# A change to a kernel

A Trainium2 kernel in raw Bass. Each change is traced through the code before it is run; then its result is given, and at the end why.

## The inputs

From the reference program:

~~~python
kernel_name = 'mk_rec_standalone_d1_rec_r8_ec5f32'
_drawn_inputs = setup_inputs
def setup_inputs(seed: int=0):
    np.random.seed(seed)
    _w = jnp.asarray
    def _rec_inputs():
        import jax
        import jax.numpy as jnp
        _rk = jax.random.key(seed)
        r_x0 = jax.random.bernoulli(jax.random.fold_in(_rk, 1), 1e-05, (1024, 12500)).astype(jnp.float32)
        r_x1 = jax.random.bernoulli(jax.random.fold_in(_rk, 2), 2e-05, (1024, 6250)).astype(jnp.float32)
        r_x2 = jax.random.bernoulli(jax.random.fold_in(_rk, 3), 5e-05, (1024, 2500)).astype(jnp.float32)
        r_x3 = jax.random.bernoulli(jax.random.fold_in(_rk, 4), 0.0001, (1024, 1250)).astype(jnp.float32)
        r_x4 = jax.random.bernoulli(jax.random.fold_in(_rk, 5), 0.0002, (1024, 625)).astype(jnp.float32)
        r_x5 = jax.random.bernoulli(jax.random.fold_in(_rk, 6), 0.0005, (1024, 250)).astype(jnp.float32)
        r_x6 = jax.random.bernoulli(jax.random.fold_in(_rk, 7), 0.001, (1024, 1000)).astype(jnp.float32)
        r_x7 = jax.random.bernoulli(jax.random.fold_in(_rk, 8), 0.002, (1024, 500)).astype(jnp.float32)
        r_x8 = jax.random.bernoulli(jax.random.fold_in(_rk, 9), 0.005, (1024, 200)).astype(jnp.float32)
        r_x9 = jax.random.bernoulli(jax.random.fold_in(_rk, 10), 0.01, (1024, 100)).astype(jnp.float32)
        return (r_x0, r_x1, r_x2, r_x3, r_x4, r_x5, r_x6, r_x7, r_x8, r_x9)
    r_x0, r_x1, r_x2, r_x3, r_x4, r_x5, r_x6, r_x7, r_x8, r_x9 = _rec_inputs()
    def _L0_rec_setup():
        import jax, jax.numpy as jnp
        import numpy as np
        VOCABS = [12500, 6250, 2500, 1250, 625, 250, 1000, 500, 200, 100]
        BATCH = 1024
        EMB_DIM = 64
        key = jax.random.key(seed)
        inp = {}
        for i, v in enumerate(VOCABS):
            key, k_idx, k_w = jax.random.split(key, 3)
            idx = jax.random.randint(k_idx, (BATCH,), 0, v)
            inp[f'x{i}'] = jax.nn.one_hot(idx, v, dtype=jnp.float32)
            inp[f'w{i}'] = jax.random.normal(k_w, (v, EMB_DIM), dtype=jnp.float32) * 0.05
        return inp
    _L0_rec_all = _L0_rec_setup()
    _L0_rec_in = {k: v for k, v in _L0_rec_all.items() if k in ('w0', 'w1', 'w2', 'w3', 'w4', 'w5', 'w6', 'w7', 'w8', 'w9')}
    del _L0_rec_all
    return {'r_x0': r_x0, 'r_x1': r_x1, 'r_x2': r_x2, 'r_x3': r_x3, 'r_x4': r_x4, 'r_x5': r_x5, 'r_x6': r_x6, 'r_x7': r_x7, 'r_x8': r_x8, 'r_x9': r_x9, 'L0_rec_w0': _L0_rec_in['w0'], 'L0_rec_w1': _L0_rec_in['w1'], 'L0_rec_w2': _L0_rec_in['w2'], 'L0_rec_w3': _L0_rec_in['w3'], 'L0_rec_w4': _L0_rec_in['w4'], 'L0_rec_w5': _L0_rec_in['w5'], 'L0_rec_w6': _L0_rec_in['w6'], 'L0_rec_w7': _L0_rec_in['w7'], 'L0_rec_w8': _L0_rec_in['w8'], 'L0_rec_w9': _L0_rec_in['w9']}
def setup_inputs(seed=0):
    import zlib
    import numpy as np
    out = dict(_drawn_inputs(seed))
    spreads = {}
    factors = {}
    for name, (base, spread) in spreads.items():
        noise = np.random.default_rng([zlib.crc32(name.encode()), seed]).standard_normal(out[name].shape)
        drawn = base * np.exp(spread * noise) if base else spread * noise
        out[name] = jnp.asarray(drawn.astype(out[name].dtype))
    for name, factor in factors.items():
        out[name] = (out[name] * factor).astype(out[name].dtype)
    return out
~~~

## The kernel

This version passes the check below.

~~~python
from contextlib import ExitStack
import concourse.bass as bass
from concourse import mybir
ALU = mybir.AluOpType
ACT = mybir.ActivationFunctionType
F32 = mybir.dt.float32
F32R = mybir.dt.float32r
U32 = mybir.dt.uint32
U8 = mybir.dt.uint8
I32 = mybir.dt.int32
P = 128
D = 64
BATCH = 1024
NB = BATCH // P
HALF = BATCH // 2
VOCABS = [12500, 6250, 2500, 1250, 625, 250, 1000, 500, 200, 100]
NT = len(VOCABS)
TILES = [-(-v // P) for v in VOCABS]
TAIL = [-(-(v - P * (tiles - 1)) // 16) * 16 if tiles > 1 else P for v, tiles in zip(VOCABS, TILES)]
H = "halves"
FULL = [2, 2, 2, 2]
ORDER = [
    (8, [[1, 1]]),
    (9, [[1]]),
    (5, [[1, 1]]),
    (4, [[2, 2, 1]]),
    (7, [[2, 1, 1]]),
    (3, [[2, 2, 2], [2, 1, 1]]),
    (1, [FULL] * 6 + [[1]]),
    (6, [[2, 2, 2, 1, 1]]),
    (0, [FULL] * 12 + [[1, 1]]),
    (2, [FULL, [2, 1, 1, 1, 1], [1, 1, 1, 1, H]]),
]
LAST = ORDER[-1][0]
CHUNK = max(FULL)
GROUP = sum(FULL)
LOAD = 4
RING = 20
LANDS = 16
SETS = 5
WHOLES = 3
PAIRS = 4
AHEAD = 3
COPY_AFTER, TURN_AFTER, TAKE_AFTER = 1, 2, 4
PROBE = 1.0 + 2.0 ** -20
class Chunk:
    def __init__(self, k, table, tile, n, at, half=None):
        self.k, self.table, self.tile, self.n, self.at = k, table, tile, n, at
        self.halves = (0, 1) if half is None else (half,)
        self.first, self.width = (half or 0) * HALF, len(self.halves) * HALF
        self.tail = tile + n == TILES[table]
        self.group = self.count = None
class Load:
    def __init__(self, i, table, tile, n, first, width, at):
        self.i, self.table, self.tile, self.n, self.at = i, table, tile, n, at
        self.first, self.width, self.length = first, width, n * width
        self.tail = tile + n == TILES[table]
        self.land, self.turn = i % LANDS, i // LANDS
class Count:
    def __init__(self, c, loads, chunks):
        self.c, self.loads, self.chunks = c, loads, chunks
        self.at, self.length = loads[0].at, sum(load.length for load in loads)
        for chunk in chunks:
            chunk.count = self
class Group:
    def __init__(self, g, place, table, tile, sizes, k):
        self.g, self.place, self.table, self.tile = g, place, table, tile
        self.whole, self.pair = g % WHOLES, g % PAIRS
        self.chunks, at = [], 0
        for n in sizes:
            if n == H:
                n = 2
                for half in range(2):
                    self.chunks.append(Chunk(k + len(self.chunks), table, tile + at, n, at, half))
            else:
                self.chunks.append(Chunk(k + len(self.chunks), table, tile + at, n, at))
            at += n
        for chunk in self.chunks:
            chunk.group = self
        self.tiles, self.end = at, k + len(self.chunks)
        self.before = P - TAIL[table] if self.chunks[-1].tail and TILES[table] > 1 else 0
        self.loads = 1 + (self.tiles > 1) + 1 if self.before else 1
def plan():
    groups, k = [], 0
    for n, (table, lists) in enumerate(ORDER):
        tile = 0
        for sizes in lists:
            groups.append(Group(len(groups), n, table, tile, sizes, k))
            k, tile = groups[-1].end, tile + groups[-1].tiles
        assert tile == TILES[table] and lists[-1][-1] == (H if table == LAST else 1)
    return groups
GROUPS = plan()
CHUNKS = [chunk for group in GROUPS for chunk in group.chunks]
NGROUPS, NCHUNKS = len(GROUPS), len(CHUNKS)
def plan_counts():
    lists = []
    for group in GROUPS:
        joined = []
        for chunk in group.chunks:
            most = 2 if group.table == LAST else LOAD
            if joined and (chunk.tail and group.table != LAST or len(chunk.halves) == 1
                           or sum(c.n for c in joined) + chunk.n > most):
                lists.append(joined)
                joined = []
            joined.append(chunk)
        lists.append(joined)
    loads, counts, at = [], [], 0
    for chunks in lists:
        one = chunks[0]
        if len(one.halves) == 1:
            parts = [(one.tile + i, 1) for i in range(2)]
        elif one.table == LAST:
            parts = [(chunk.tile, chunk.n) for chunk in chunks]
        else:
            parts = [(one.tile, sum(chunk.n for chunk in chunks))]
        length = sum(n for _, n in parts) * one.width
        at = 0 if at + length > RING * BATCH else at
        own = []
        for tile, n in parts:
            own.append(Load(len(loads) + len(own), one.table, tile, n, one.first, one.width, at))
            at += own[-1].length
        counts.append(Count(len(counts), own, chunks))
        place = own[0].at
        for chunk in chunks:
            chunk.place, place = place, place + chunk.n * chunk.width
            chunk.load = max((load for load in own if load.at < place), key=lambda load: load.at)
        for load in own:
            load.count = counts[-1]
        loads += own
    for load in loads:
        had = [other.count for other in loads[:load.i] if other.land == load.land or
               other.at < load.at + load.length and load.at < other.at + other.length]
        load.free = max([count.c + 1 for count in had] + [0])
    return loads, counts
LOADS, COUNTS = plan_counts()
NCOUNTS = len(COUNTS)
BEGIN = [min(g.chunks[0].k for g in GROUPS if g.place == n) for n in range(NT)]
END = [max(g.end for g in GROUPS if g.place == n) for n in range(NT)]
W_LOADS = [sum(other.loads for other in GROUPS[:group.g + 1] if other.whole == group.whole)
           for group in GROUPS]
FLAG_MAX = P * sum(TILES) * BATCH
def due(k, after):
    return [n for n in range(NT - 1) if min(END[n] - 1 + after, NCHUNKS - 1) == k]
def rec_kernel(nc, xs, ws, out):
    x_dram = [x[0:P * (n - 1)].rearrange("(p t) b -> p (t b)", p=P) if n > 1 else None
              for n, x in zip(TILES, xs)]
    x_end = [x[max(P * (n - 2) + rows, 0):P * (n - 1) + rows] for n, rows, x in zip(TILES, TAIL, xs)]
    w_dram = [w.rearrange("(p t) d -> p (t d)", p=P) for w in ws]
    with ExitStack() as ctx:
        def sb(name, shape, dt):
            return ctx.enter_context(nc.sbuf_tensor(name, shape, dt))
        def sem(name):
            return ctx.enter_context(nc.semaphore(name))
        sums = ctx.enter_context(nc.psum_tensor("sums", [P, NB, 512], F32))
        x_ring = sb("x_ring", [P, RING * BATCH], F32)
        is_set = [sb(f"is_set{i}", [P, CHUNK * BATCH], F32R) for i in range(SETS)]
        is_one = [sb(f"is_one{i}", [P, LOAD * BATCH], U8) for i in range(2)]
        one_counts = sb("one_counts", [P, NCOUNTS + 1], F32)
        set_counts = sb("set_counts", [P, NCHUNKS], F32)
        one_sum = sb("one_sum", [P, 1], F32)
        set_sum = sb("set_sum", [P, 1], F32)
        odd_sum = sb("odd_sum", [P, 1], F32)
        inexact = sb("inexact", [P, 1], F32)
        minus_ones = sb("minus_ones", [P, 1], F32)
        odd_flag = sb("odd_flag", [1, 1], I32)
        ones = sb("ones", [P, 1], F32)
        identity = sb("identity", [P, P], F32)
        probe = sb("probe", [P, 1], F32)
        probe_high = sb("probe_high", [P, 1], F32R)
        whole = [sb(f"whole{i}", [P, 2, GROUP, D], F32) for i in range(WHOLES)]
        high = [sb(f"high{i}", [P, GROUP, 2 * D], F32R) for i in range(PAIRS)]
        low = [sb(f"low{i}", [P, GROUP, 2 * D], F32R) for i in range(PAIRS)]
        turned = [sb(f"turned{i}", [P, BATCH], F32) for i in range(2)]
        total = sb("total", [P, BATCH], F32)
        weight = sb("weight", [P, 1], F32)
        results = sb("results", [P, NT + 1, NB, D], F32)
        w_landed = [sem(f"w_landed{i}") for i in range(WHOLES)]
        x_landed = [sem(f"x_landed{s}") for s in range(LANDS)]
        x_multiplied = sem("x_multiplied")
        ones_counted = sem("ones_counted")
        set_counted = sem("set_counted")
        squared = sem("squared")
        high_ready = sem("high_ready")
        probe_ready = sem("probe_ready")
        parts_ready = sem("parts_ready")
        constants = sem("constants")
        unit_ready = sem("unit_ready")
        sums_copied = sem("sums_copied")
        sums_turned = sem("sums_turned")
        emb_copied = sem("emb_copied")
        added = sem("added")
        total_turned = sem("total_turned")
        total_weighted = sem("total_weighted")
        squared_sum = sem("squared_sum")
        fm_ready = sem("fm_ready")
        sums_counted = sem("sums_counted")
        odd_summed = sem("odd_summed")
        flag_ready = sem("flag_ready")
        stored = sem("stored")
        gx_landed = sem("gx_landed")
        gw_landed = sem("gw_landed")
        gz_landed = sem("gz_landed")
        gx_ready = sem("gx_ready")
        g_multiplied = sem("g_multiplied")
        g_added = sem("g_added")
        g_chain = sem("g_chain")
        g_done = sem("g_done")
        block = ctx.enter_context(nc.Block())
        def in_ring(at, length):
            return x_ring[:, at:at + length]
        def part_of(group, part):
            return part[group.pair][:, 0:group.tiles, :].rearrange("p t (m d) -> p m t d", m=2)
        def summing(n, half):
            return 2 * (n % 2) + half
        def turning(n):
            return sums[:, 4 + n % 2, :].rearrange("p (b d) -> p b d", d=D)
        turned_total = sums[:, 6:8, :].rearrange("p a (b m d) -> p (a b) m d", m=2, d=D)
        halves = (slice(0, NB // 2), slice(NB // 2, NB))
        half_squared = turned[NT % 2][:, 0:NB * D].rearrange("p (b d) -> p b d", d=D)
        g_total = in_ring(2 * BATCH, 2 * NB * D).rearrange("p (b m d) -> p b m d", m=2, d=D)
        g_weights = in_ring(4 * BATCH, 2 * D).rearrange("p (m d) -> p m d", m=2)
        @block.sync
        def _(sp):
            free = 0
            for load in LOADS:
                if load.free > free:
                    free = load.free
                    sp.wait_ge(ones_counted, free)
                    sp.wait_ge(set_counted, COUNTS[free - 1].chunks[-1].k + 1)
                at = load.tile * BATCH + load.first
                sp.dma_start(in_ring(load.at, load.length),
                             x_end[load.table][:, load.first:load.first + load.width] if load.tail else
                             x_dram[load.table][:, at:at + load.length]
                             ).then_inc(x_landed[load.land], 16)
            for n, (t, _) in enumerate(ORDER[:-1]):
                sp.wait_ge(emb_copied, n + 1)
                sp.dma_start(out[t + 1], results[:, t + 1, :, :]).then_inc(stored, 16)
            for half, blocks in enumerate(halves):
                sp.wait_ge(fm_ready, half + 1)
                sp.dma_start(out[0][:, blocks, :], results[:, 0, blocks, :]).then_inc(stored, 16)
            sp.wait_ge(flag_ready, 1)
            odd = sp.value_load(odd_flag[0:1, 0:1], min_val=0, max_val=FLAG_MAX)
            sp.wait_ge(stored, 16 * (NT + 2))
            with sp.If(odd != 0):
                base = zeros = 0
                for t in range(NT):
                    end, rows = TILES[t] - 1, TAIL[t]
                    if end:
                        with sp.Fori(0, end) as i:
                            sp.wait_ge(g_multiplied, base + i + 1)
                            sp.dma_start(in_ring(0, BATCH), x_dram[t][:, bass.ds(i * BATCH, BATCH)]
                                         ).then_inc(gx_landed, 16)
                            sp.dma_start(g_weights[:, 0, :], w_dram[t][:, bass.ds(i * D, D)]
                                         ).then_inc(gw_landed, 16)
                    sp.wait_ge(g_multiplied, base + end + 1)
                    sp.dma_start(in_ring(0, BATCH), x_end[t]).then_inc(gx_landed, 16)
                    w_end, before = w_dram[t][:, end * D:TILES[t] * D], P - rows if end else 0
                    if before:
                        sp.dma_start(g_weights[0:before, 0, :], w_end[rows:P]).then_inc(gz_landed, 16)
                        zeros += 1
                        sp.wait_ge(gz_landed, 16 * zeros)
                    sp.dma_start(g_weights[before:P, 0, :], w_end[0:P - before]).then_inc(gw_landed, 16)
                    base += TILES[t]
                sp.wait_ge(g_done, 1)
                for n in range(NT + 1):
                    sp.dma_start(out[n], results[:, n, :, :]).then_inc(stored, 16)
                sp.wait_ge(stored, 16 * (NT + 2) + 16 * (NT + 1))
        @block.scalar
        def _(act):
            def load_w(group):
                if group.g >= WHOLES:
                    act.wait_ge(parts_ready, group.g - WHOLES + 1)
                at, w, landed = group.tile * D, w_dram[group.table], w_landed[group.whole]
                straight = group.tiles - 1 if group.before else group.tiles
                if straight:
                    act.dma_start(whole[group.whole][:, 0, 0:straight, :], w[:, at:at + straight * D]
                                  ).then_inc(landed, 16)
                if group.before:
                    before, rows = group.before, P - group.before
                    end = whole[group.whole][:, 0, straight, :]
                    w_end = w[:, at + straight * D:at + group.tiles * D]
                    act.dma_start(end[before:P], w_end[0:rows]).then_inc(landed, 16)
                    act.dma_start(end[0:before], w_end[rows:P]).then_inc(landed, 16)
            def square(group):
                act.wait_ge(w_landed[group.whole], 16 * W_LOADS[group.g])
                w = whole[group.whole][:, :, 0:group.tiles, :]
                nc.scalar.activation(w[:, 1], w[:, 0], ACT.Square).then_inc(squared, 1)
            def count_set(chunk):
                for load in chunk.count.loads:
                    if load.i <= chunk.load.i and (load is chunk.load or len(chunk.halves) == 1):
                        act.wait_ge(x_landed[load.land], 16 * (load.turn + 1))
                if chunk.k >= SETS:
                    act.wait_ge(x_multiplied, chunk.k - SETS + 1)
                length = chunk.n * chunk.width
                nc.scalar.activation(
                    is_set[chunk.k % SETS][:, 0:length], in_ring(chunk.place, length).bitcast(U32),
                    ACT.Sign, accum_out=set_counts[:, chunk.k:chunk.k + 1]).then_inc(set_counted, 1)
            def copy_sums(n):
                act.wait_ge(x_multiplied, END[n])
                if n >= 2:
                    act.wait_ge(sums_turned, n - 1)
                    act.wait_ge(added, n - 1)
                at = summing(n, 0)
                nc.scalar.activation(turned[n % 2][:, :].rearrange("p (a b) -> p a b", a=2),
                                     sums[:, at:at + 2, :], ACT.Copy).then_inc(sums_copied, 1)
            def copy_emb(n, t):
                act.wait_ge(sums_turned, n + 1)
                nc.scalar.activation(results[:, t + 1, :, :], turning(n), ACT.Copy
                                     ).then_inc(emb_copied, 1)
            for group in GROUPS[:AHEAD]:
                load_w(group)
            act.wait_ge(constants, 8)
            for group in GROUPS[:AHEAD - 1]:
                square(group)
            for group in GROUPS:
                for c, chunk in enumerate(group.chunks):
                    count_set(chunk)
                    if c == min(1, len(group.chunks) - 1):
                        if group.g + AHEAD < NGROUPS:
                            load_w(GROUPS[group.g + AHEAD])
                    if c == min(2, len(group.chunks) - 1) and group.g + AHEAD - 1 < NGROUPS:
                        square(GROUPS[group.g + AHEAD - 1])
                    for n in due(chunk.k, COPY_AFTER):
                        copy_sums(n)
                    for n in due(chunk.k, TAKE_AFTER):
                        copy_emb(n, ORDER[n][0])
            n = NT - 1
            act.wait_ge(sums_turned, n)
            for half, blocks in enumerate(halves):
                act.wait_ge(added, n + half + 1)
                nc.scalar.activation(turned[n % 2][:, half * HALF:(half + 1) * HALF],
                                     sums[:, summing(n, half), :], ACT.Copy).then_inc(sums_copied, 1)
                act.wait_ge(total_turned, half + 1)
                nc.scalar.activation(half_squared[:, blocks, :], turned_total[:, blocks, 0, :], ACT.Square,
                                     scale=0.5).then_inc(squared_sum, 1)
            act.wait_ge(sums_turned, NT)
            nc.scalar.activation(results[:, LAST + 1, :, :], turning(n), ACT.Copy).then_inc(emb_copied, 1)
            act.wait_ge(emb_copied, NT)
            act.dma_start(out[LAST + 1], results[:, LAST + 1, :, :]).then_inc(stored, 16)
            act.wait_ge(odd_summed, 1)
            nc.scalar.activation(odd_flag[0:1, 0:1], sums[0:1, summing(NT - 2, 0), 0:1], ACT.Copy
                                 ).then_inc(flag_ready, 1)
        @block.gpsimd
        def _(pool):
            pool.wait_ge(constants, 8)
            nc.gpsimd.affine_select(identity[:, :], identity[:, :], [[-1, P]], ALU.is_equal, 0.0, base=0,
                                    channel_multiplier=1).then_inc(unit_ready, 1)
            nc.gpsimd.tensor_copy(probe_high[:, :], probe[:, :]).then_inc(probe_ready, 1)
            def weigh():
                pool.wait_ge(added, NT - 1)
                nc.gpsimd.tensor_scalar(total[:, :], total[:, :], weight[:, 0:1], None, ALU.mult
                                        ).then_inc(total_weighted, 1)
            adds_after = {}
            for n in range(NT - 1):
                ready = min(END[n] - 1 + COPY_AFTER, NCHUNKS - 1)
                at = min(CHUNKS[ready].group.g + AHEAD - 1, NGROUPS - 1)
                adds_after[at] = adds_after.get(at, []) + [n]
            for group in GROUPS:
                g = group.g
                w, upper = whole[group.whole][:, :, 0:group.tiles, :], part_of(group, high)
                pool.wait_ge(squared, g + 1)
                if g >= PAIRS:
                    pool.wait_ge(x_multiplied, GROUPS[g - PAIRS].end)
                nc.gpsimd.tensor_copy(upper, w).then_inc(high_ready, 1)
                pool.wait_ge(high_ready, g + 1)
                nc.gpsimd.tensor_tensor(part_of(group, low), w, upper.bitcast(F32),
                                        ALU.subtract).then_inc(parts_ready, 1)
                for n in adds_after.get(g, []):
                    pool.wait_ge(sums_copied, n + 1)
                    if n:
                        pool.wait_ge(added, n)
                        nc.gpsimd.tensor_tensor(total[:, :], total[:, :], turned[n % 2][:, :], ALU.add
                                                ).then_inc(added, 1)
                    else:
                        nc.gpsimd.tensor_copy(total[:, :], turned[n % 2][:, :]).then_inc(added, 1)
            weigh()
        @block.tensor
        def _(pe):
            def multiply(chunk):
                group, n = chunk.group, chunk.group.place
                pe.wait_ge(set_counted, chunk.k + 1)
                if chunk.k == BEGIN[n] and n >= 2:
                    pe.wait_ge(sums_copied, n - 1)
                x = is_set[chunk.k % SETS]
                for t in range(chunk.n):
                    for part in (low, high):
                        w = part[group.pair][:, chunk.at + t, :]
                        first = chunk.k == BEGIN[n] and t == 0 and part is low
                        for half in chunk.halves:
                            at = t * chunk.width + half * HALF - chunk.first
                            last = nc.tensor.matmul(sums[:, summing(n, half), :], w,
                                                    x[:, at:at + HALF], start=first, stop=False,
                                                    skip_group_check=True)
                last.then_inc(x_multiplied, 1)
            def turn(n, blocks):
                for b in range(blocks.start, blocks.stop):
                    last = nc.tensor.transpose(turning(n)[:, b, :], turned[n % 2][0:D, b * P:(b + 1) * P],
                                               identity[0:D, 0:D])
                return last
            pe.wait_ge(constants, 8)
            pe.wait_ge(unit_ready, 1)
            for group in GROUPS:
                pe.wait_ge(parts_ready, group.g + 1)
                for chunk in group.chunks:
                    multiply(chunk)
                    for n in due(chunk.k, TURN_AFTER):
                        pe.wait_ge(sums_copied, n + 1)
                        if n >= 2:
                            pe.wait_ge(emb_copied, n - 1)
                        turn(n, slice(0, NB)).then_inc(sums_turned, 1)
            n = NT - 1
            for half, blocks in enumerate(halves):
                pe.wait_ge(added, n + half + 1)
                for b in range(blocks.start, blocks.stop):
                    last = nc.tensor.transpose(turned_total[:, b, :, :], total[:, b * P:(b + 1) * P],
                                               identity[:, :])
                last.then_inc(total_turned, 1)
            pe.wait_ge(emb_copied, n - 1)
            for half, blocks in enumerate(halves):
                pe.wait_ge(sums_copied, n + half + 1)
                last = turn(n, blocks)
            last.then_inc(sums_turned, 1)
            pe.wait_ge(sums_counted, 4)
            flag = sums[0:1, summing(NT - 2, 0), 0:1]
            nc.tensor.matmul(flag, odd_sum[:, :], ones[:, 0:1], start=True, stop=False,
                             skip_group_check=True)
            nc.tensor.matmul(flag, inexact[:, :], ones[:, 0:1], start=False, stop=False,
                             skip_group_check=True)
            for half in range(2):
                pe.wait_ge(ones_counted, NCOUNTS + half)
                last = nc.tensor.matmul(flag, one_counts[:, NCOUNTS - 1 + half:NCOUNTS + half],
                                        minus_ones[:, :], start=False, stop=half == 1,
                                        skip_group_check=True)
            last.then_inc(odd_summed, 1)
            pe.wait_ge(flag_ready, 1)
            odd = pe.value_load(odd_flag[0:1, 0:1], min_val=0, max_val=FLAG_MAX)
            with pe.If(odd != 0):
                with pe.Fori(0, sum(TILES)) as i:
                    pe.wait_ge(gx_landed, 16 * (i + 1))
                    pe.wait_ge(gw_landed, 16 * (i + 1))
                    pe.wait_ge(gx_ready, 2 * (i + 1))
                    for b in range(NB):
                        block_b = slice(b * P, (b + 1) * P)
                        nc.tensor.matmul(sums[:, b, 0:D], in_ring(0, BATCH)[:, block_b],
                                         g_weights[:, 0, :], start=True, stop=True,
                                         skip_group_check=True)
                        last = nc.tensor.matmul(sums[:, b, D:2 * D], in_ring(BATCH, BATCH)[:, block_b],
                                                g_weights[:, 1, :], start=False, stop=True,
                                                skip_group_check=True)
                    last.then_inc(g_multiplied, 1)
        @block.vector
        def _(dve):
            nc.vector.memset(ones[:, :], 1.0).then_inc(constants, 1)
            nc.vector.memset(identity[:, :], 1.0).then_inc(constants, 1)
            nc.vector.memset(minus_ones[:, :], -1.0).then_inc(constants, 1)
            nc.vector.memset(probe[:, :], PROBE).then_inc(constants, 1)
            nc.vector.memset(weight[0:D, :], 1.0).then_inc(constants, 1)
            nc.vector.memset(weight[D:, :], 0.5).then_inc(constants, 1)
            nc.vector.memset(one_counts[:, :], 0.0).then_inc(constants, 1)
            nc.vector.memset(set_counts[:, :], 0.0).then_inc(constants, 1)
            dve.wait_ge(constants, 8)
            def count_ones(at, length, c):
                if c >= 2:
                    dve.wait_ge(ones_counted, c - 1)
                nc.vector.tensor_scalar(
                    is_one[c % 2][:, 0:length], in_ring(at, length), 1.0, None, ALU.is_equal, ALU.add,
                    accum_out=one_counts[:, c:c + 1]).then_inc(ones_counted, 1)
            dve.wait_ge(probe_ready, 1)
            nc.vector.tensor_scalar(inexact[:, :], probe_high[:, :].bitcast(F32), 1.0, None, ALU.not_equal
                                    ).then_inc(sums_counted, 1)
            for count in COUNTS[:-1]:
                for load in count.loads:
                    dve.wait_ge(x_landed[load.land], 16 * (load.turn + 1))
                count_ones(count.at, count.length, count.c)
            n = NT - 1
            dve.wait_ge(total_weighted, 1)
            for half in range(2):
                dve.wait_ge(x_multiplied, NCHUNKS - 1 + half)
                at = slice(half * HALF, (half + 1) * HALF)
                nc.vector.scalar_tensor_tensor(out=total[:, at], in0=sums[:, summing(n, half), :],
                                               scalar=weight[:, 0:1], in1=total[:, at], op0=ALU.mult,
                                               op1=ALU.add).then_inc(added, 1)
                if half == 0:
                    dve.wait_ge(ones_counted, NCOUNTS - 1)
                    nc.vector.tensor_reduce(one_sum[:, :], one_counts[:, 0:NCOUNTS - 1],
                                            mybir.AxisListType.X, ALU.add).then_inc(sums_counted, 1)
            dve.wait_ge(set_counted, NCHUNKS)
            nc.vector.tensor_reduce(set_sum[:, :], set_counts[:, :], mybir.AxisListType.X, ALU.add
                                    ).then_inc(sums_counted, 1)
            dve.wait_ge(sums_counted, 3)
            nc.vector.tensor_tensor(odd_sum[:, :], set_sum[:, :], one_sum[:, :], ALU.subtract
                                    ).then_inc(sums_counted, 1)
            final = COUNTS[-1]
            for load in final.loads:
                dve.wait_ge(x_landed[load.land], 16 * (load.turn + 1))
            part = final.length // 2
            count_ones(final.at, part, NCOUNTS - 1)
            for half, blocks in enumerate(halves):
                dve.wait_ge(squared_sum, half + 1)
                nc.vector.scalar_tensor_tensor(out=results[:, 0, blocks, :], in0=half_squared[:, blocks, :],
                                               scalar=2.0, in1=turned_total[:, blocks, 1, :],
                                               op0=ALU.mult, op1=ALU.subtract).then_inc(fm_ready, 1)
            count_ones(final.at + part, part, NCOUNTS)
            dve.wait_ge(flag_ready, 1)
            odd = dve.value_load(odd_flag[0:1, 0:1], min_val=0, max_val=FLAG_MAX)
            with dve.If(odd != 0):
                steps = [0]
                def g_link(ins):
                    ins.then_inc(g_chain, 1)
                    steps[0] += 1
                    dve.wait_ge(g_chain, steps[0])
                emb_sum, q_total, fm = g_total[:, :, 0, :], g_total[:, :, 1, :], results[:, 0, :, :]
                dve.wait_ge(stored, 16 * (NT + 2))
                nc.vector.nop().then_inc(g_multiplied, 1)
                g_link(nc.vector.memset(g_total[:, :, :, :], 0.0))
                base = 0
                for t in range(NT):
                    emb = results[:, t + 1, :, :]
                    g_link(nc.vector.memset(emb, 0.0))
                    def add_tile(i):
                        dve.wait_ge(gx_landed, 16 * (base + i + 1))
                        dve.wait_ge(gw_landed, 16 * (base + i + 1))
                        x, w = in_ring(0, BATCH), g_weights[:, 0, :]
                        nc.vector.tensor_tensor(in_ring(BATCH, BATCH), x, x, ALU.mult
                                                ).then_inc(gx_ready, 1)
                        nc.vector.tensor_tensor(g_weights[:, 1, :], w, w, ALU.mult).then_inc(gx_ready, 1)
                        dve.wait_ge(g_multiplied, base + i + 2)
                        nc.vector.tensor_tensor(emb, emb, sums[:, :, 0:D], ALU.add)
                        nc.vector.tensor_tensor(q_total, q_total, sums[:, :, D:2 * D], ALU.add
                                                ).then_inc(g_added, 1)
                        dve.wait_ge(g_added, base + i + 1)
                    if TILES[t] > 1:
                        with dve.Fori(0, TILES[t] - 1) as i:
                            add_tile(i)
                    add_tile(TILES[t] - 1)
                    base += TILES[t]
                    g_link(nc.vector.tensor_tensor(emb_sum, emb_sum, emb, ALU.add))
                g_link(nc.vector.tensor_tensor(fm, emb_sum, emb_sum, ALU.mult))
                g_link(nc.vector.tensor_tensor(fm, fm, q_total, ALU.subtract))
                nc.vector.tensor_scalar(fm, fm, 0.5, None, ALU.mult).then_inc(g_done, 1)
def kernel(**inputs):
    import numpy as _np
    import concourse.bacc as _bacc
    from concourse.bass_utils import run_bass_kernel_spmd as _run
    nc = _bacc.Bacc("TRN2", target_bir_lowering=False, num_devices=1)
    arrays, xs, ws = {}, [], []
    for i, (tiles, rows) in enumerate(zip(TILES, TAIL)):
        x, w = _np.asarray(inputs[f"r_x{i}"]), _np.asarray(inputs[f"L0_rec_w{i}"])
        full = P * (tiles - 1)
        x = _np.pad(x.T, ((0, full + rows - VOCABS[i]), (0, 0)))
        w = _np.pad(w, ((0, full + P - VOCABS[i]), (0, 0)))
        w = _np.concatenate([w[:full].reshape(P, tiles - 1, D), w[full:].reshape(P, 1, D)], 1)
        for name, a, aps in ((f"in_x{i}_dram", x, xs), (f"in_w{i}_dram", w.reshape(P * tiles, D), ws)):
            a = _np.ascontiguousarray(a)
            arrays[name] = a
            aps.append(nc.dram_tensor(name, a.shape, F32, kind="ExternalInput").ap())
    out = nc.dram_tensor("out_0_dram", (NT + 1, P, NB, D), F32, kind="ExternalOutput").ap()
    rec_kernel(nc, xs, ws, out)
    r = _run(nc, [arrays], core_ids=[0])
    got = r.results[0]["out_0_dram"]
    return _np.ascontiguousarray(got.transpose(2, 1, 0, 3).reshape(BATCH, (NT + 1) * D))
~~~

## The check

Each version is built for the chip and then run in the instruction-level simulator with its race detector on. The run must end, and the outputs must be finite and agree with the reference within bounds. A version can fail by a data race, a semaphore race, a deadlock, NaN or inf, wrong values, a read of memory that it has not written, or a refusal by the build. The simulator fills memory that was never written with NaN and refuses most reads of bytes that still belong to an earlier tile.

## Change 1, to the kernel above

~~~diff
--- before.py
+++ after.py
@@ -7,6 +7,7 @@
 F32R = mybir.dt.float32r
 U32 = mybir.dt.uint32
 U8 = mybir.dt.uint8
+BF16 = mybir.dt.bfloat16
 I32 = mybir.dt.int32
 P = 128
 D = 64
@@ -71,14 +72,14 @@
             if n == H:
                 n = 2
                 for half in range(2):
-                    self.chunks.append(Chunk(k + len(self.chunks), table, tile + at, n, at, half))
+                    self.chunks.append(Chunk(k + len(self.chunks), table, tile + at, 1, at, half))
             else:
                 self.chunks.append(Chunk(k + len(self.chunks), table, tile + at, n, at))
             at += n
         for chunk in self.chunks:
             chunk.group = self
         self.tiles, self.end = at, k + len(self.chunks)
-        self.before = P - TAIL[table] if self.chunks[-1].tail and TILES[table] > 1 else 0
+        self.before = P - TAIL[table] if tile + at == TILES[table] > 1 else 0
         self.loads = 1 + (self.tiles > 1) + 1 if self.before else 1
 def plan():
     groups, k = [], 0
@@ -98,8 +99,8 @@
         joined = []
         for chunk in group.chunks:
             most = 2 if group.table == LAST else LOAD
-            if joined and (chunk.tail and group.table != LAST or len(chunk.halves) == 1
-                           or sum(c.n for c in joined) + chunk.n > most):
+            if joined and (chunk.tail or sum(c.n for c in joined) + chunk.n > most or
+                           len(chunk.halves) < len(joined[0].halves)):
                 lists.append(joined)
                 joined = []
             joined.append(chunk)
@@ -108,17 +109,19 @@
     for chunks in lists:
         one = chunks[0]
         if len(one.halves) == 1:
-            parts = [(one.tile + i, 1) for i in range(2)]
+            parts = [(one.tile, 1), (one.tile + 1, 1)]
         elif one.table == LAST:
             parts = [(chunk.tile, chunk.n) for chunk in chunks]
         else:
             parts = [(one.tile, sum(chunk.n for chunk in chunks))]
-        length = sum(n for _, n in parts) * one.width
+        length = sum(n for _, n in parts) * BATCH
         at = 0 if at + length > RING * BATCH else at
         own = []
-        for tile, n in parts:
-            own.append(Load(len(loads) + len(own), one.table, tile, n, one.first, one.width, at))
-            at += own[-1].length
+        for first in range(0, BATCH, one.width):
+            for i, (tile, n) in enumerate(parts):
+                here = at + first + sum(m for _, m in parts[:i]) * BATCH
+                own.append(Load(len(loads) + len(own), one.table, tile, n, first, one.width, here))
+        at += length
         counts.append(Count(len(counts), own, chunks))
         place = own[0].at
         for chunk in chunks:
@@ -127,12 +130,14 @@
         for load in own:
             load.count = counts[-1]
         loads += own
+    counts[-1].loads.sort(key=lambda load: load.at)
     for load in loads:
         had = [other.count for other in loads[:load.i] if other.land == load.land or
                other.at < load.at + load.length and load.at < other.at + other.length]
         load.free = max([count.c + 1 for count in had] + [0])
     return loads, counts
 LOADS, COUNTS = plan_counts()
+FINAL = COUNTS.pop()
 NCOUNTS = len(COUNTS)
 BEGIN = [min(g.chunks[0].k for g in GROUPS if g.place == n) for n in range(NT)]
 END = [max(g.end for g in GROUPS if g.place == n) for n in range(NT)]
@@ -155,13 +160,14 @@
         x_ring = sb("x_ring", [P, RING * BATCH], F32)
         is_set = [sb(f"is_set{i}", [P, CHUNK * BATCH], F32R) for i in range(SETS)]
         is_one = [sb(f"is_one{i}", [P, LOAD * BATCH], U8) for i in range(2)]
-        one_counts = sb("one_counts", [P, NCOUNTS + 1], F32)
-        set_counts = sb("set_counts", [P, NCHUNKS], F32)
+        one_counts = sb("one_counts", [P, NCOUNTS], F32)
+        set_counts = sb("set_counts", [P, NCHUNKS + 1], F32)
         one_sum = sb("one_sum", [P, 1], F32)
         set_sum = sb("set_sum", [P, 1], F32)
         odd_sum = sb("odd_sum", [P, 1], F32)
         inexact = sb("inexact", [P, 1], F32)
-        minus_ones = sb("minus_ones", [P, 1], F32)
+        minus_ones = sb("minus_ones", [P, 1], BF16)
+        flag_sum = sb("flag_sum", [1, 1], F32)
         odd_flag = sb("odd_flag", [1, 1], I32)
         ones = sb("ones", [P, 1], F32)
         identity = sb("identity", [P, P], F32)
@@ -194,6 +200,10 @@
         squared_sum = sem("squared_sum")
         fm_ready = sem("fm_ready")
         sums_counted = sem("sums_counted")
+        pieces_ready = sem("pieces_ready")
+        half_multiplied = sem("half_multiplied")
+        masked = sem("masked")
+        flag_added = sem("flag_added")
         odd_summed = sem("odd_summed")
         flag_ready = sem("flag_ready")
         stored = sem("stored")
@@ -208,6 +218,8 @@
         block = ctx.enter_context(nc.Block())
         def in_ring(at, length):
             return x_ring[:, at:at + length]
+        def upper(words):
+            return words.bitcast(BF16).rearrange("p (e h) -> p e h", h=2)[:, :, 1]
         def part_of(group, part):
             return part[group.pair][:, 0:group.tiles, :].rearrange("p t (m d) -> p m t d", m=2)
         def summing(n, half):
@@ -215,6 +227,10 @@
         def turning(n):
             return sums[:, 4 + n % 2, :].rearrange("p (b d) -> p b d", d=D)
         turned_total = sums[:, 6:8, :].rearrange("p a (b m d) -> p (a b) m d", m=2, d=D)
+        last_ones = is_one[NCOUNTS % 2][:, :].bitcast(BF16)
+        flag_terms = turned[(NT - 1) % 2][0:1, 0:HALF]
+        pieces = results[:, 0, :, :].rearrange("p b d -> p (b d)")[:, 0:6 * D].rearrange(
+            "p (i e) -> p i e", i=3)
         halves = (slice(0, NB // 2), slice(NB // 2, NB))
         half_squared = turned[NT % 2][:, 0:NB * D].rearrange("p (b d) -> p b d", d=D)
         g_total = in_ring(2 * BATCH, 2 * NB * D).rearrange("p (b m d) -> p b m d", m=2, d=D)
@@ -286,9 +302,7 @@
                 w = whole[group.whole][:, :, 0:group.tiles, :]
                 nc.scalar.activation(w[:, 1], w[:, 0], ACT.Square).then_inc(squared, 1)
             def count_set(chunk):
-                for load in chunk.count.loads:
-                    if load.i <= chunk.load.i and (load is chunk.load or len(chunk.halves) == 1):
-                        act.wait_ge(x_landed[load.land], 16 * (load.turn + 1))
+                act.wait_ge(x_landed[chunk.load.land], 16 * (chunk.load.turn + 1))
                 if chunk.k >= SETS:
                     act.wait_ge(x_multiplied, chunk.k - SETS + 1)
                 length = chunk.n * chunk.width
@@ -324,6 +338,12 @@
                         copy_sums(n)
                     for n in due(chunk.k, TAKE_AFTER):
                         copy_emb(n, ORDER[n][0])
+            for load in FINAL.loads[2:]:
+                act.wait_ge(x_landed[load.land], 16 * (load.turn + 1))
+            act.wait_ge(x_multiplied, NCHUNKS - SETS + 1)
+            nc.scalar.activation(is_set[NCHUNKS % SETS][:, 0:BATCH],
+                                 in_ring(FINAL.at + BATCH, BATCH).bitcast(U32), ACT.Sign,
+                                 accum_out=set_counts[:, NCHUNKS:]).then_inc(set_counted, 1)
             n = NT - 1
             act.wait_ge(sums_turned, n)
             for half, blocks in enumerate(halves):
@@ -338,8 +358,10 @@
             act.wait_ge(emb_copied, NT)
             act.dma_start(out[LAST + 1], results[:, LAST + 1, :, :]).then_inc(stored, 16)
             act.wait_ge(odd_summed, 1)
-            nc.scalar.activation(odd_flag[0:1, 0:1], sums[0:1, summing(NT - 2, 0), 0:1], ACT.Copy
-                                 ).then_inc(flag_ready, 1)
+            nc.scalar.activation(flag_terms, sums[0:1, summing(NT - 2, 0), :], ACT.Copy,
+                                 accum_out=flag_sum[:, :]).then_inc(flag_added, 1)
+            act.wait_ge(flag_added, 1)
+            nc.scalar.activation(odd_flag[:, :], flag_sum[:, :], ACT.Copy).then_inc(flag_ready, 1)
         @block.gpsimd
         def _(pool):
             pool.wait_ge(constants, 8)
@@ -357,14 +379,23 @@
                 adds_after[at] = adds_after.get(at, []) + [n]
             for group in GROUPS:
                 g = group.g
-                w, upper = whole[group.whole][:, :, 0:group.tiles, :], part_of(group, high)
+                w, first = whole[group.whole][:, :, 0:group.tiles, :], part_of(group, high)
                 pool.wait_ge(squared, g + 1)
                 if g >= PAIRS:
                     pool.wait_ge(x_multiplied, GROUPS[g - PAIRS].end)
-                nc.gpsimd.tensor_copy(upper, w).then_inc(high_ready, 1)
+                if g == NGROUPS - 1:
+                    nc.gpsimd.tensor_copy(pieces[:, 0, :].rearrange("p (m d) -> p m d", m=2),
+                                          whole[group.whole][:, :, group.tiles - 1, :]
+                                          ).then_inc(pieces_ready, 1)
+                nc.gpsimd.tensor_copy(first, w).then_inc(high_ready, 1)
                 pool.wait_ge(high_ready, g + 1)
-                nc.gpsimd.tensor_tensor(part_of(group, low), w, upper.bitcast(F32),
+                nc.gpsimd.tensor_tensor(part_of(group, low), w, first.bitcast(F32),
                                         ALU.subtract).then_inc(parts_ready, 1)
+                if g == NGROUPS - 1:
+                    for i in range(2):
+                        pool.wait_ge(pieces_ready, i + 1)
+                        nc.gpsimd.tensor_tensor(pieces[:, i + 1, :], pieces[:, i, :], upper(pieces[:, i, :]),
+                                                ALU.subtract).then_inc(pieces_ready, 1)
                 for n in adds_after.get(g, []):
                     pool.wait_ge(sums_copied, n + 1)
                     if n:
@@ -374,6 +405,13 @@
                     else:
                         nc.gpsimd.tensor_copy(total[:, :], turned[n % 2][:, :]).then_inc(added, 1)
             weigh()
+            for half in range(2):
+                for load in FINAL.loads[2 * half:2 * half + 2]:
+                    pool.wait_ge(x_landed[load.land], 16 * (load.turn + 1))
+                pool.wait_ge(ones_counted, NCOUNTS - 1)
+                nc.gpsimd.tensor_scalar(last_ones[:, half * BATCH:(half + 1) * BATCH],
+                                        in_ring(FINAL.at + half * BATCH, BATCH), 1.0, None, ALU.is_equal
+                                        ).then_inc(masked, 1)
         @block.tensor
         def _(pe):
             def multiply(chunk):
@@ -392,6 +430,15 @@
                                                     x[:, at:at + HALF], start=first, stop=False,
                                                     skip_group_check=True)
                 last.then_inc(x_multiplied, 1)
+            def multiply_last(half):
+                load = FINAL.loads[2 + half]
+                pe.wait_ge(x_landed[load.land], 16 * (load.turn + 1))
+                pe.wait_ge(pieces_ready, 3)
+                for i in range(3):
+                    last = nc.tensor.matmul(sums[:, summing(NT - 1, half), :], upper(pieces[:, i, :]),
+                                            upper(in_ring(load.at, HALF)), start=False, stop=False,
+                                            skip_group_check=True)
+                return last
             def turn(n, blocks):
                 for b in range(blocks.start, blocks.stop):
                     last = nc.tensor.transpose(turning(n)[:, b, :], turned[n % 2][0:D, b * P:(b + 1) * P],
@@ -402,6 +449,9 @@
             for group in GROUPS:
                 pe.wait_ge(parts_ready, group.g + 1)
                 for chunk in group.chunks:
+                    if chunk.k == NCHUNKS - 1:
+                        multiply_last(0).then_inc(half_multiplied, 1)
+                        multiply_last(1)
                     multiply(chunk)
                     for n in due(chunk.k, TURN_AFTER):
                         pe.wait_ge(sums_copied, n + 1)
@@ -420,18 +470,16 @@
                 pe.wait_ge(sums_copied, n + half + 1)
                 last = turn(n, blocks)
             last.then_inc(sums_turned, 1)
+            flag = sums[0:1, summing(NT - 2, 0), :]
+            for i in range(4):
+                pe.wait_ge(masked, i // 2 + 1)
+                nc.tensor.matmul(flag, minus_ones[:, :], last_ones[:, i * HALF:(i + 1) * HALF], start=i == 0,
+                                 stop=False, skip_group_check=True)
             pe.wait_ge(sums_counted, 4)
-            flag = sums[0:1, summing(NT - 2, 0), 0:1]
-            nc.tensor.matmul(flag, odd_sum[:, :], ones[:, 0:1], start=True, stop=False,
+            nc.tensor.matmul(flag[:, 0:1], inexact[:, :], ones[:, 0:1], start=False, stop=False,
                              skip_group_check=True)
-            nc.tensor.matmul(flag, inexact[:, :], ones[:, 0:1], start=False, stop=False,
-                             skip_group_check=True)
-            for half in range(2):
-                pe.wait_ge(ones_counted, NCOUNTS + half)
-                last = nc.tensor.matmul(flag, one_counts[:, NCOUNTS - 1 + half:NCOUNTS + half],
-                                        minus_ones[:, :], start=False, stop=half == 1,
-                                        skip_group_check=True)
-            last.then_inc(odd_summed, 1)
+            nc.tensor.matmul(flag[:, 0:1], odd_sum[:, :], ones[:, 0:1], start=False, stop=True,
+                             skip_group_check=True).then_inc(odd_summed, 1)
             pe.wait_ge(flag_ready, 1)
             odd = pe.value_load(odd_flag[0:1, 0:1], min_val=0, max_val=FLAG_MAX)
             with pe.If(odd != 0):
@@ -468,39 +516,36 @@
             dve.wait_ge(probe_ready, 1)
             nc.vector.tensor_scalar(inexact[:, :], probe_high[:, :].bitcast(F32), 1.0, None, ALU.not_equal
                                     ).then_inc(sums_counted, 1)
-            for count in COUNTS[:-1]:
+            for count in COUNTS:
                 for load in count.loads:
                     dve.wait_ge(x_landed[load.land], 16 * (load.turn + 1))
                 count_ones(count.at, count.length, count.c)
             n = NT - 1
             dve.wait_ge(total_weighted, 1)
             for half in range(2):
-                dve.wait_ge(x_multiplied, NCHUNKS - 1 + half)
+                if half == 0:
+                    dve.wait_ge(half_multiplied, 1)
+                else:
+                    dve.wait_ge(x_multiplied, NCHUNKS)
                 at = slice(half * HALF, (half + 1) * HALF)
                 nc.vector.scalar_tensor_tensor(out=total[:, at], in0=sums[:, summing(n, half), :],
                                                scalar=weight[:, 0:1], in1=total[:, at], op0=ALU.mult,
                                                op1=ALU.add).then_inc(added, 1)
                 if half == 0:
-                    dve.wait_ge(ones_counted, NCOUNTS - 1)
-                    nc.vector.tensor_reduce(one_sum[:, :], one_counts[:, 0:NCOUNTS - 1],
-                                            mybir.AxisListType.X, ALU.add).then_inc(sums_counted, 1)
-            dve.wait_ge(set_counted, NCHUNKS)
+                    dve.wait_ge(ones_counted, NCOUNTS)
+                    nc.vector.tensor_reduce(one_sum[:, :], one_counts[:, :], mybir.AxisListType.X, ALU.add
+                                            ).then_inc(sums_counted, 1)
+            dve.wait_ge(set_counted, NCHUNKS + 1)
             nc.vector.tensor_reduce(set_sum[:, :], set_counts[:, :], mybir.AxisListType.X, ALU.add
                                     ).then_inc(sums_counted, 1)
             dve.wait_ge(sums_counted, 3)
             nc.vector.tensor_tensor(odd_sum[:, :], set_sum[:, :], one_sum[:, :], ALU.subtract
                                     ).then_inc(sums_counted, 1)
-            final = COUNTS[-1]
-            for load in final.loads:
-                dve.wait_ge(x_landed[load.land], 16 * (load.turn + 1))
-            part = final.length // 2
-            count_ones(final.at, part, NCOUNTS - 1)
             for half, blocks in enumerate(halves):
                 dve.wait_ge(squared_sum, half + 1)
                 nc.vector.scalar_tensor_tensor(out=results[:, 0, blocks, :], in0=half_squared[:, blocks, :],
                                                scalar=2.0, in1=turned_total[:, blocks, 1, :],
                                                op0=ALU.mult, op1=ALU.subtract).then_inc(fm_ready, 1)
-            count_ones(final.at + part, part, NCOUNTS)
             dve.wait_ge(flag_ready, 1)
             odd = dve.value_load(odd_flag[0:1, 0:1], min_val=0, max_val=FLAG_MAX)
             with dve.If(odd != 0):
~~~

### Trace

1. The hunks in order.
- `BF16` is added. Half chunks get n=1 (first tile of the last pair only). `before` is now decided by the group's end.
- `plan_counts`: split rule, `parts`, length in BATCH, loads emitted by half. The last count's loads are sorted by `at`, then popped as `FINAL`.
- `one_counts` loses a column and `set_counts` gains one; `minus_ones` becomes bf16; `flag_sum` and four semaphores are added.
- Helper `upper`; views `last_ones` (in `is_one`), `flag_terms` (in `turned[1]`), `pieces` (in `results[:,0]`).
- ACT: `count_set` waits on one load; an extra Sign over the last tile; a two-step flag.
- Pool: pieces, then `is_equal` masks. PE: `multiply_last`, flag matmuls over 512 columns. DVE: final counts removed, waits changed.

2. Last table planning. Table 2 has 20 tiles: FULL=8, `[2,1,1,1,1]`=6, `[1,1,1,1,H]`=4+2=6. The H chunks have tile=18, n=1, at=4, halves 0 and 1. `tail = tile+n == 20` gives 19, false, so `chunk.tail` never holds in table 2. `before`: `tile + at == TILES[table] > 1` is 14+6=20; `tile` is the Group argument (the inner chunks use `tile + at` without rebinding). `TAIL[2]`: 2500-2432=68, rounded to 80; before=48. The assertion on H still holds. For other tables the new form equals the old.

3. Count lists. Joining half 0 onto the preceding join: the last group's 1s join as [1,1],[1,1]; half 0 meets sum 2+1>2, so it splits. Half 1 then: `chunk.tail` false, sum 1+1=2 not >2, halves equal, so both join. `one.width`=512, `parts`=[(18,1),(19,1)], length=2*1024. Loads: first=0: tile 18 at `at`, tile 19 at `at+1024`; first=512: tile 18 at `at+512`, tile 19 at `at+1536`. Each length 512. For other lists width is 1024, one pass, `here` as before. Tail loads: non-last tables split on `chunk.tail`, unchanged.

4. Chunk places: `place` = own[0].at = A; half 0 at A, half 1 at A+512. `chunk.load` is the load with greatest `at` < end: half 0, end A+512: candidate A only (A+512 is not less). Half 1, end A+1024: A+512. So one load each suffices for `count_set`. For other chunks a count with several loads occurs in table 2 only, whose chunks each match one load; fine.

5. Sort: FINAL.loads = [18h0, 18h1, 19h0, 19h1] by `at`. The sort follows `loads += own`, so `loads` order and `i` remain. `loads` emission order is 18h0, 19h0, 18h1, 19h1. `load.free`: `had` may include `count.c+1`; could a load be freed by FINAL itself? Lands are i%16, and four consecutive loads do not collide; no overlap. So free ≤ NCOUNTS, and `COUNTS[free-1]` exists. The sync wait on `ones_counted` ≤ NCOUNTS, produced by DVE; `set_counted` ≥ chunk.k+1 as before.

6. Overwrites in the ring: earlier readers are `count_ones` and Sign, both waited for. FINAL bytes are the last loaded, so nothing overwrites them before the guarded path. There sync writes `in_ring(0,...)` after `flag_ready` and `stored`; FINAL readers all precede `flag_ready` (masks via `masked`, then PE, then ACT; Sign by ACT order and `set_counted`; `multiply_last` on PE before).

7. `multiply_last`: `upper(in_ring(load.at, HALF))` bitcasts [128,512] F32 to [128,1024] BF16, h=1 the high half. x is 0 or 1, high half bf16 exact: 1.0=0x3F80. Tail tile: `x_end` covers rows 128*18+80-... : `x[max(P*(n-2)+rows,0):P*(n-1)+rows]`, i.e. 2384 to 2512, 128 rows. The first 48 rows repeat rows already in `x_dram`, and `end[0:before]` receives `w_end[rows:P]`, zero padding. So `whole` at tile 5 has zeros for partitions 0..47; `pieces` reads `whole[..., group.tiles-1, :]`, index 5. Right.

8. Operands: bf16 stationary [128,128] with stride 2 elements, moving [128,512] stride 2, N=512, fp32 sum in one bank. Both operands are bf16, legal. Start is 2 bytes past a 4-byte boundary; the Trainium skill's SBUF page allows a bf16 operand at a multiple of two bytes. Could the stationary stride be refused? Its tensor engine page gives column steps to 1,024. Accumulating into a bank begun by float32r `start=True` is fine: bank summing(9, half), 2*(1)+half = 2,3; the first chunk of table 2 opened it.

9. Pieces: residual by truncation. pieces0=w (fp32, 24 bits); pieces1=w-hi(w) exact, 16 bits; pieces2 has 8 bits. Sum of three uppers is nearly exact w. `upper(pieces[:, i, :])`: pieces is a view [p, 3, 128] of `results[:,0]`, 384 of 512 columns; slice [128,128] F32 bitcast to [128,256] BF16. `results[:,0]` contiguous per slice, so bitcasting works provided the AP's last dim is unit step. The rearrange `p b d -> p (b d)` merges contiguously. The Pool subtract mixes F32 in0 with BF16 in1, F32 out; mixed dtypes read through conversion. The tensor_copy for piece 0 copies [p, 2, 64] from `whole` [p, m, d]: `whole` is [P,2,GROUP,D] so `[:, :, 5, :]` gives [P,2,D]. Shape matches.

10. Waits: piece 0 is read after `squared`, and issued before `parts_ready`; `whole` of the last group is not reloaded. `pieces_ready` counts 1,2,3; loop i=0 waits 1, i=1 waits 2. Only Pool increments. PE waits 3. Name clash: `upper` inside Pool was the local; it is renamed `first`, so the outer function resolves. In `multiply`, `first` is its own local.

11. Race on `results[:,0]`: DVE writes fm there after `squared_sum`, which follows ACT after `total_turned` after `added` n+1, after `half_multiplied`. Half 0's fm writes blocks 0..3, columns 0..255 = pieces 0,1 — while `multiply_last(1)` reads pieces on PE? `total_turned` is a PE increment after `multiply_last(1)` in program order, and matmuls complete in issue order, so fm follows. Is that order seen by a race detector? `total_turned` is incremented by a PE instruction later in PE's queue; the wait on it covers earlier PE instructions.

12. `half_multiplied`: order on PE before last chunk: chunk NCHUNKS-2 (half 0), then `multiply_last(0)` increments, `multiply_last(1)`, then chunk NCHUNKS-1 (half 1), `x_multiplied` = NCHUNKS. DVE reads bank 2 after `half_multiplied`; the PE writes bank 3 meanwhile. No collision. Bank 3 after `x_multiplied` NCHUNKS. Right.

13. PE deadlock: does `multiply_last` wait for 19h loads, which sync issues with no late dependence? `free` ≤ NCOUNTS-1-ish counts by DVE; those do not depend on the last chunk. `pieces_ready` 3 comes on Pool right after `parts_ready`, before `adds_after`. Fine.

14. ACT's extra Sign: in_ring(FINAL.at+1024, 1024) as U32, after loads[2:]. Writes `is_set[NCHUNKS%5]`, last used by chunk NCHUNKS-5; waits `x_multiplied >= NCHUNKS-4`, satisfied when chunk index NCHUNKS-5 is done. PE does not need ACT between. `set_counted` reaches NCHUNKS+1. `set_counts` has NCHUNKS+1 columns; slice `[:, NCHUNKS:]` is [P,1]. Place: after all chunk work including `due` copies. The `copy_emb` of the `due` copies waits on `sums_turned`, as before.

15. Masks: `last_ones = is_one[NCOUNTS%2]`, U8 [P,4096] bitcast to BF16 [P,2048]; two halves of 1024. The buffer's previous user is count NCOUNTS-2 (same parity), done when `ones_counted >= NCOUNTS-1`. The count NCOUNTS-1 uses the other. Good. Half 0 waits loads 18h0, 18h1; half 1 the 19s. Pool writes bf16 from is_equal: 1.0/0.0. Pool and the DVE wait: `ones_counted` single engine increments in order.

16. Flag: `flag = sums[0:1, summing(8,0), :]` = bank 0, [1,512]. Bank 0's last reader is copy_sums(8), which precedes `sums_copied` 9, and PE passed `sums_copied` later. `minus_ones` bf16 [P,1] stationary, M=1; moving [128,512] bf16. First start=True clears, sets all 512 columns. Then `inexact` F32 lhsT [P,1], rhs `ones[:,0:1]` F32, start=False accumulates in column 0; `odd_sum` likewise. All matched. memset of `minus_ones` with -1.0 in bf16 is fine.

17. Arithmetic: set_sum counts signs over all chunks plus the tail tile; chunks cover tile 18 both halves; one_sum covers COUNTS without FINAL; masks subtract FINAL's ones, all 2048. Sum over 512 columns is: odd_sum total − FINAL ones = 0 when all inputs are 0 or 1. Individual columns are small integers, so the ACT sum is exact. The Sign on the U32 view gives 1 for nonzero. ACT reads bank 0, [1,512], writes `flag_terms` in `turned[1][0:1, 0:512]`, with accum_out `flag_sum`. Is `turned[1]` still being read? n=NT-1=9 uses `turned[1]`; its transposes precede `sums_turned` NT, which ACT waited on. Pool's adds of `turned[1]` (n=7) finished earlier. Good. `flag_sum` is written with accum_out, initialised by the instruction? `set_counts` was memset beforehand while `flag_sum` is not; `one_counts` was too. Does accum_out add to the old bytes?

18. The skill's activation page says the accumulator output adds the results along the free dim into the engine's accumulator, and does not say that the destination is read. `set_counts` is memset to 0.0, which suggests caution rather than proof: `one_counts` on DVE is memset too, and every column of each is written before the reduce. Were the output to accumulate into memory, it would read `flag_sum`, which was never written. The engine-side accumulator being carried over from the earlier Signs is the other question; the passing kernel takes successive `set_counts` columns to be independent (each Sign would otherwise give cumulative sums and a nonzero flag), so each instruction likely restarts it. The question of the unset `flag_sum` stays a residual risk.

19. `flag_added` wait precedes the copy to I32. The `flag_ready` path is unchanged: `value_load` 0, fallback skipped. DVE's `stored` etc. remain. `sums_counted`: inexact 1, one_sum 2, set_sum 3, odd 4; PE waits 4. DVE `set_counted` NCHUNKS+1: ACT's extra Sign precedes its `added` wait, and its loads are ready. DVE half 1 of `added` waits `x_multiplied` NCHUNKS, unaffected. `one_sum` reads `one_counts[:, :]` with NCOUNTS columns, all written.

20. Pool's masks come after `weigh`; they race no total readers. `total_weighted` precedes. Pool reading FINAL while PE and ACT read is read-only. Space: `flag_sum` 4 bytes, small; `set_counts` changes by chunks; `is_set` unchanged. PSUM unchanged.

21. Weighing: planning, landing waits, pieces and flag all close. The riskiest access is fm over `pieces` in `results[:, 0]`, closed by `act.wait_ge(total_turned, half + 1)`, whose increment comes after `multiply_last` on PE. Remaining doubt lies in `flag_sum` never being preset and in the stride-2 bf16 operands. A pass is forecast.

Verdict before the run: it passes the check (chance of passing: 77 in 100).

### Result

The version passed the check. It also gave the right result on a Trainium2 chip.

## Why change 1 passed

A near version was refused by the build:

~~~text
AssertionError: ran out of SBUF while allocating tensor results (dt.float32[128, 11, 8, 64]); need 22528B, have 19260B (base=210084, top=229344)
  line 602, in kernel: rec_kernel(nc, xs, ws, out)
  line 184, in rec_kernel: results = sb("results", [P, NT + 1, NB, D], F32)
  line 156, in sb: return ctx.enter_context(nc.sbuf_tensor(name, shape, dt))
~~~

From that version to this one:

~~~diff
--- before.py
+++ after.py
@@ -169,6 +169,4 @@
         minus_ones = sb("minus_ones", [P, 1], BF16)
         flag_sum = sb("flag_sum", [1, 1], F32)
-        flag_terms = sb("flag_terms", [1, HALF], F32)
-        pieces = sb("pieces", [P, 3, 2 * D], F32)
         odd_flag = sb("odd_flag", [1, 1], I32)
         ones = sb("ones", [P, 1], F32)
@@ -231,4 +229,7 @@
         turned_total = sums[:, 6:8, :].rearrange("p a (b m d) -> p (a b) m d", m=2, d=D)
         last_ones = is_one[NCOUNTS % 2][:, :].bitcast(BF16)
+        flag_terms = turned[(NT - 1) % 2][0:1, 0:HALF]
+        pieces = results[:, 0, :, :].rearrange("p b d -> p (b d)")[:, 0:6 * D].rearrange(
+            "p (i e) -> p i e", i=3)
         halves = (slice(0, NB // 2), slice(NB // 2, NB))
         half_squared = turned[NT % 2][:, 0:NB * D].rearrange("p (b d) -> p b d", d=D)
@@ -358,5 +359,5 @@
             act.dma_start(out[LAST + 1], results[:, LAST + 1, :, :]).then_inc(stored, 16)
             act.wait_ge(odd_summed, 1)
-            nc.scalar.activation(flag_terms[:, :], sums[0:1, summing(NT - 2, 0), :], ACT.Copy,
+            nc.scalar.activation(flag_terms, sums[0:1, summing(NT - 2, 0), :], ACT.Copy,
                                  accum_out=flag_sum[:, :]).then_inc(flag_added, 1)
             act.wait_ge(flag_added, 1)
~~~

The tightest place is SBUF space, and it shapes the riskiest reuse of memory. The message gives base=210084, need 22528B, have 19260B: `results` was 3268 B short. The near version allocates `flag_terms` (512 x 4 = 2048 B per partition) and `pieces` (3 x 128 x 4 = 1536 B). Dropping both frees 3584 B, so, without allocator padding, `results` starts at 206500 and ends at 229028, 316 B below top=229344.

The line `pieces = results[:, 0, :, :]...` puts the three weight pieces where DVE later writes fm, and `flag_terms = turned[(NT - 1) % 2][0:1, 0:HALF]` reuses `turned[1]`. Both reuses hold by order in the code. fm waits `squared_sum`; ACT increments it after `act.wait_ge(total_turned, half + 1)`; PE increments that behind both `multiply_last` calls, and the Trainium skill's tensor engine page says matmuls complete in program order. `flag_terms` is written after `act.wait_ge(sums_turned, NT)`, past the last transposes out of `turned[1]`. Removing either wait is not run. The space rule comes from the message; the ordering rule from the code and that page.

The trace in hindsight. The forecast was right. Step 11 decided the reuse of `results[:, 0]`, and step 17 that of `turned[1]`; both close on the right lines.

Step 20 is false in "`set_counts` changes by chunks": NCHUNKS is unchanged, so it gains one column, 4 B. `one_counts` loses three columns, not the one of step 1 (one list merged, FINAL popped, the extra column gone), 12 B. Step 20 formed no total and missed that the placement of the two views is what makes the build fit.

Step 13's "NCOUNTS-1-ish" was a guess. The check fails a read of unwritten memory, so the pass answers the doubt of step 18 about an unset `flag_sum`; right outputs alone would not, since the `If(odd != 0)` path rewrites every output. The build took the stride-2 bf16 operands of step 8; the column steps that step 8 cites are, on that page, a condition for fast weight load and not a limit on what is legal.

To carry over. When a change adds scratch to a kernel whose SBUF is nearly full, add up the bytes, and where scratch is laid over a later output, follow the semaphore chain from its last reader to that output's first write.
